# A change to a kernel

A Trainium2 kernel in Tile for eight cores. Each change is traced through the code before it is run; then its result is given, and at the end why.

## The inputs

From the reference program:

~~~python
kernel_name = 'mk_vit_tower_d1_tok_img512_r4_f4bdf6'
~~~

The reference program's inputs, by name, type and shape, before any split over the cores:

~~~text
x: bfloat16 [128, 3, 196, 196]
L0_tok_W: bfloat16 [128, 588]
L0_tok_b: bfloat16 [128]
L0_tok_token: bfloat16 [1, 128]
L0_tok_pos: bfloat16 [197, 128]
L0_attn_lambda_real: bfloat16 [128]
L0_attn_lambda_imag: bfloat16 [128]
L0_attn_B: bfloat16 [128, 128, 2]
L0_attn_C: bfloat16 [128, 128, 2]
L0_attn_D: bfloat16 [128]
L0_attn_log_step: bfloat16 [128, 1]
L0_ffn_w_gating: bfloat16 [128, 6]
L0_ffn_gamma: bfloat16 [128]
L0_ffn_w1: bfloat16 [6, 128, 512]
L0_ffn_w2: bfloat16 [6, 512, 128]
~~~

## The kernel

This version passes the check below. Parts that the changes do not touch are left out, as marked.

~~~python
import math
from concourse import bass, mybir
from concourse.replica_groups import get_cc_xor_peer_info
F32 = mybir.dt.float32
BF16 = mybir.dt.bfloat16
FP16 = mybir.dt.float16
I32 = mybir.dt.int32
ALU = mybir.AluOpType
ACT = mybir.ActivationFunctionType
AX = mybir.AxisListType
ENG = mybir.EngineType
T = 7
R = 28
NG = 4
CH = 4 * R
E = 6
WARM = 12
FR = 5
TICK, WARM_COLS = 3.41, 3300
FILL = 0.7
ONCHIP = (3,)
NB = 12
def turn(g):
    return [4 * q + s for q in range(3) for s in ((0, 2, 1, 3) if g in ONCHIP else range(4))]
def block(g, j):
    return 6 * (j % 4 // 2) + 2 * (j // 4) + j % 2 if g in ONCHIP else j
LN_EPS = 1e-5
ORDER = (
    r"2222022220222222020020020030330333<03<300333<30033<30033300330<303<0333033<0<<3<<300<<03<3333<<333=F",
    r"3==F==4=111=4F44==F4=F=F=F=4==F44F4=4=F44=44F4F4F4F44==44444=44==4444=44=4=44=44=4=4===44=444444444=",
    r"=4=45>55>5F>>>F5>55GP>>GGGPGPGPP>G55>G5PG>5>G5PGG>P>PG>PG5PG>PG5>PG5P>4GP>GG4G>>G4G>>>G4G>G>4G>G4G>G",
    r"GG>4PG>>GG6G?6>H?>?>6H?>?H>H?>?HQ>QQQHQQHQHH?>H?Q>?HHQ>QH>QHQ>HQH>QHQH>Q66HQ6H6H?QH>?6HQ>Q68Q>8H6?QQ",
    r"8H?>H?>H>>6HQ9Q68H>Q88HHQ889>88HQ9Q889>HI8QQHHHQ>H9IHIHI9HQ>IHHHH9QHQ>9QHH8H88HRI@HI89H@8II98I@8I9R8",
    r"8I99I8I9IH98RR8HR9@@H9R@@@R9RRBH@@@BH@RBBRRBCHRBCR9BRBHRBBRCRBB7CJBBCRJB7RBRJRBBRR7CCBRCRCRRC7RBRCBB",
    r"R7SCCBRCSRSBRJR7SJRBCRJSCJR7SRJCLJJRCJRRRLJRLLRRRLLMTLLMT::LLMTCLLATMLLM:;ALLTLLMMMTALLTMLLARSMLR:LS",
    r"MTALTRTSMUMSUASUMSUSMMATMTTT;MUT;TUTVVTDDVVTVMVKWVVWEKVWTWKTWWTKUTTUTKVUTVVUWKUVUVUWVKUVWVEWEWWWWTWT",
    r"NNTTWTWUVUOWVUVUWUVUVWVVWVWWWWWWWOOWWWWWWWXX",
)
def input_shard_spec():
    return {"x": (("core_a", "core_b", "hbm"), None, None, None)}
def kernel(tc, ins, outs):
    nc = tc.nc
    out = outs[0]
    V, S, PE, G, SP = nc.vector, nc.scalar, nc.tensor, nc.gpsimd, nc.sync
    x = ins["x"]
    with (
# ... lines 47 to 50 left out
        tc.tile_pool(name="dram", bufs=1, space=bass.MemoryType.DRAM) as dp,
        tc.psum_pool(name="pfr", bufs=1) as pfr,
        tc.psum_pool(name="psm", bufs=2) as psm,
    ):
        with tc.manual_schedule():
            colb = cp.tile([128, 8], BF16, name="colb")
            def pcolumn(eng, k, ap):
                eng.dma_start(out=colb[:, k:k + 1], in_=ap)
            def one_d(n):
                return ins[n].rearrange("(p o) -> p o", o=1)
            def iota_i(shape, pattern, base, mult, name):
                ti = cp.tile(shape, I32, name=name + "i")
                G.iota(ti[:], pattern, base=base, channel_multiplier=mult)
                return ti
            def iota_f(shape, pattern, base, mult, name):
                ti = iota_i(shape, pattern, base, mult, name)
                tf = cp.tile(shape, F32, name=name)
                V.tensor_copy(tf[:], ti[:])
                return tf
            frs = [pfr.tile([128, 512], F32, name=f"fr{k}") for k in range(FR)]
            pjunk = pfr.tile([128, 512], F32, name="pjunk")
            def f32v(k, w):
                return frs[k][:, 0:512 // w * w].rearrange("p (k w) -> p k w", w=w)
            def bf16v(k, w):
                return frs[k][:].bitcast(BF16)[:, 0:1024 // w * w].rearrange("p (k w) -> p k w", w=w)
            NA = T + 1
            NT = NA + R + 1
            warm = cp.tile([128, 1], F32, name="warm")
# ... lines 79 to 83 left out
            wsb = cp.tile([128, 588], BF16, name="wsb")
            SP.dma_start(out=wsb[:], in_=ins["L0_tok_W"][:, :])
            wdup = cp.tile([128, 14, 106], BF16, name="wdup")
            G.memset(wdup[:, :, 42:64], 0.0)
            pcolumn(S, 0, one_d("L0_tok_b"))
            possb = cp.tile([98, 2, 128], BF16, name="possb")
# ... lines 90 to 95 left out
            def load_images(g):
                xt = xp.tile([128, 6144], BF16, name="xt")[0:106, 0:5488].rearrange("p (b r w) -> p b r w", b=2, r=14)
                for b in range(4):
                    for c in range(3):
                        q0 = 64 * (b // 2) + 14 * c
                        (G if g == 0 and b == 3 else SP).dma_start(
                            out=xt[q0:q0 + 14, b % 2, :, :],
                            in_=x[4 * g + b, c].rearrange("(r p) w -> p r w", p=14),
                        )
                xts.append(xt)
            load_images(0)
            bsb = cp.tile([128, 128, 2], BF16, name="bsb")
            G.dma_start(out=bsb[:], in_=ins["L0_attn_B"][:, :, :])
            csb = cp.tile([128, 128, 2], BF16, name="csb")
            G.dma_start(out=csb[:], in_=ins["L0_attn_C"][:, :, :])
            pcolumn(G, 4, one_d("L0_attn_D"))
            wgs = cp.tile([128, E], BF16, name="wgs")
            G.dma_start(out=wgs[:], in_=ins["L0_ffn_w_gating"][:, :])
            pcolumn(G, 5, one_d("L0_ffn_gamma"))
            ogs = [kp.tile([128, T, 128], BF16, name=f"og{g}") for g in range(NG)]
            xds = [dp.tile([NB * 128, 130], BF16, name=f"xd{g}") for g in range(2)]
            w1 = cp.tile([128, E, 512], BF16, name="w1")
            w2 = cp.tile([128, E, 4, 128], BF16, name="w2")
# ... lines 119 to 123 left out
            junk = cp.tile([128, 512], BF16, name="junk")
            V.memset(junk[:], 0.0)
            def heat(n, cols=512):
                for _ in range(n):
                    PE.matmul(pjunk[:, 0:cols], lhsT=junk[:, 0:128], rhs=junk[:, 0:cols], start=True, stop=True)
            heat(WARM)
            ident = cp.tile([128, 128], BF16, name="ident")
            V.tensor_scalar(ident[:], dif[:], 0.0, None, ALU.is_equal)
            cent = cp.tile([128, 128], BF16, name="cent")
            G.tensor_scalar(cent[:], dif[:], 0.0, -1.0 / 128, ALU.is_equal, ALU.add)
            col = cp.tile([128, 5], F32, name="col")
# ... lines 135 to 137 left out
            hcls = cp.tile([128, 1], F32, name="hcls")
            G.tensor_add(hcls[:], ctok, cpos0)
            ltri = cp.tile([128, 128], BF16, name="ltri")
            G.tensor_scalar(ltri[:], dif[:], 0.0, None, ALU.is_gt)
            identf = cp.tile([128, 128], F32, name="identf")
            G.tensor_scalar(identf[:], dif[:], 0.0, None, ALU.is_equal)
            avg = cp.tile([128, 1], BF16, name="avg")
            G.memset(avg[:], 1.0 / 128)
            ccs = [cp.tile([128, 128], BF16, name=f"cc{k}") for k in range(2)]
            for k in range(2):
                G.tensor_copy(ccs[k][:], csb[:, :, k])
            sgn = cp.tile([128, 2, R + 1], F32, name="sgn")
            dtab = cp.tile([128, 2, 4, R + 1], F32, name="dtab")
            G.memset(dtab[:], 0.0)
            scol = cp.tile([128, 3], F32, name="scol")
# ... lines 153 to 157 left out
            wt = cp.tile([128, 14, 128], BF16, name="wt")
# ... lines 159 to 166 left out
            step = cp.tile([128, 1], F32, name="step")
            S.activation(step[:], cls_, ACT.Exp)
            th = cp.tile([128, 1], F32, name="th")
            V.tensor_mul(th[:], cim, step[:])
            dec = cp.tile([128, 1], F32, name="dec")
            V.tensor_mul(dec[:], cre, step[:])
            mag = cp.tile([128, NA], F32, name="mag")
            S.activation(mag[:], idx[:, 0:NA], ACT.Exp, scale=dec[:])
            ang = cp.tile([128, NT], F32, name="ang")
            V.tensor_scalar(ang[:], idx[:], th[:], None, ALU.mult)
            kk = cp.tile([128, NT], F32, name="kk")
# ... lines 178 to 186 left out
            sn = cp.tile([128, NT], F32, name="sn")
            S.activation(sn[:], ang[:], ACT.Sin)
            cs = cp.tile([128, NT], F32, name="cs")
# ... lines 190 to 193 left out
            pre = cp.tile([128, NA], F32, name="pre")
            V.tensor_mul(pre[:], mag[:], cs[:, 0:NA])
            pim = cp.tile([128, NA], F32, name="pim")
            V.tensor_mul(pim[:], mag[:], sn[:, 0:NA])
            ctab, stab = cs[:, NA:NT], sn[:, NA:NT]
            sc = cp.tile([128, 12], F32, name="sc")
# ... lines 200 to 206 left out
            V.scalar_tensor_tensor(t0, pim[:, 1:2], cim, t0, ALU.mult, ALU.add)
            V.scalar_tensor_tensor(t1, pim[:, 1:2], cre, t1, ALU.mult, ALU.subtract)
            V.tensor_mul(kre, t0, den)
            V.tensor_mul(kim, t1, den)
            V.tensor_scalar(nkim, kim, -1.0, None, ALU.mult)
            dg = cp.tile([128, 2, NA, 128], BF16, name="dg")
            for j in (1, 2, 3, 0, 4, 5, 6, 7):
                V.tensor_scalar(dg[:, 0, j, :], ident[:], pre[:, j:j + 1], None, ALU.mult)
                if j < 5:
                    S.activation(dg[:, 1, j, :], ident[:], ACT.Copy, scale=pim[:, j:j + 1])
                else:
                    G.tensor_scalar(dg[:, 1, j, :], ident[:], pim[:, j:j + 1], None, ALU.mult)
            heat(2)
            ppos = bf16v(2, 196)[:, 0]
            for k in range(2):
                PE.transpose(ppos[:, 98 * k:98 * k + 98], possb[:, k, :], ident[0:98, 0:98])
            heat(1)
            post = cp.tile([128, T, R], F32, name="post")
            V.tensor_scalar(post[:], ppos.rearrange("h (r i) -> h i r", i=T), cb, None, ALU.add)
            G.tensor_copy(sgn[:, 0, :], stab)
            G.tensor_scalar(sgn[:, 1, :], stab, -1.0, None, ALU.mult)
            G.tensor_scalar(dtab[:, :, :, 1:], dtab[:, :, :, 1:], mag[:, T:T + 1], None, ALU.add)
            ones = cp.tile([128, 128], BF16, name="ones")
            G.memset(ones[:], 1.0)
            one6 = cp.tile([128, E], F32, name="one6")
            G.memset(one6[:], 1.0)
            prioi = iota_i([128, T, E], [[0, T], [-1, E]], E, 0, "prio")
            thri = iota_i([128, E, T], [[0, E], [128, T]], 128, 0, "thr")
            bidxi = iota_i([1, E, E], [[1, E], [0, E]], 0, 0, "bidx")
            firsti = iota_i([128, T, E], [[0, T], [128, E]], 0, 0, "first")
            apti = iota_i([128, E], [[-128, E]], 640, 0, "apt")
            G.memset(ogs[3][:], 0.0)
            wg7 = cp.tile([128, E + 1], BF16, name="wg7")
            vmask = cp.tile([128, 8, E], BF16, name="vmask")
            gt = cp.tile([128, 2, T, 128], BF16, name="gt")
            mm = cp.tile([128, 8, 2, 128], BF16, name="mm")
            kt = cp.tile([128, T, 128], BF16, name="kt")
            iota16 = cp.tile([128, NB * 128], FP16, name="iota16")
            pcoli = iota_i([128, NB], [[128, NB]], 0, 1, "pcol")
            ohs = [cp.tile([128, 8, E], BF16, name=f"oh{g}") for g in range(NG)]
            for oh in ohs:
                G.memset(oh[:], 0.0)
            consts = {}
            for name, t_ in dict(prio=prioi, thr=thri, bidx=bidxi, pcol=pcoli, first=firsti, apt=apti).items():
                consts[name] = cp.tile(t_.shape, F32, name=name + "f")
# ... lines 252 to 254 left out
            for xd in xds:
                for k in range(2):
                    SP.dma_start(out=xd[:].rearrange("(p b) d -> p (b d)", p=128)[:, 780 * k:780 * k + 780],
                                 in_=ogs[3][:].rearrange("p i d -> p (i d)")[:, 0:780])
            HOP = 0.125
            busy = {"PE": 17.9, "V": 20.2, "S": 19.5, "G": 24.5, "SP": 37.0}
            known = {"x0": 18.7, "x1": 23.9, "x2": 34.5, "x3": 40.0}
            banks = {0: 17.0, 1: 17.0, 2: 20.2, 3: 0.0, 4: 0.0}
            now = [0.0]
            pick = [None]
            VS = ("V", "S")
            class Bank:
                idx = 0
            def at(engine, cost, after=None, name=None, take=(), drop=(), lag=0.0, needs=(), dense=1.0):
                return engine, cost, after, name, take, drop, lag, needs, dense
            def copy(o, i):
                (V.tensor_copy if pick[0] == "V" else S.copy)(o, i)
            def publish(name):
                known[name] = now[0]
# ... lines 274 to 317 left out
            def state_space():
                bb = cp.tile([128, 3, 128], BF16, name="bb")
                tmpb = cp.tile([128, 2, 128], F32, name="tmpb")
# ... lines 321 to 332 left out
                ca = cp.tile([128, 2, 128], BF16, name="ca")
                cb2 = cp.tile([128, 2, 128], BF16, name="cb2")
# ... lines 335 to 385 left out
            s0 = cp.tile([128, 2], F32, name="s0")
            HALF = ((0, 4), (4, T))
            def rsqrt(y, a, n, width, tag):
                bits = wp.tile([128, width], I32, name="bits" + tag)
# ... lines 390 to 393 left out
                for _ in range(2):
                    s_ = wp.tile([128, width], F32, name="nsq" + tag)
# ... lines 396 to 401 left out
            def chunked(name, n, pool=wp):
                t_ = pool.tile([128, T * (CH + 1)], BF16, name=name)
                return t_[:, 0:T * n].rearrange("p (i c) -> p i c", i=T)
            recvs = [kp.tile([CH, 7, T * 128], BF16, name=f"recv{g}") for g in range(NG)]
            clsd = dp.tile([1, 128], BF16, name="clsd")
            yds = [dp.tile([NB * 128, 128], BF16, name=f"yd{g}") for g in range(NG)]
            w1f = w1[:].rearrange("d e h -> d (e h)")
            w2f = w2[:].rearrange("h e c d -> h (e c d)")
            live = [{} for _ in range(NG)]
            def embed(g):
                n = CH + 1 if g == 0 else CH
                pes = [Bank(), Bank()]
                yield at("PE", 0.2, take=pes, needs=[f"x{g}"], dense=0.65)
                xv = xts[g].rearrange("p b r (a i q) -> p q i (b r a)", i=T, q=14)
                hh = live[g]["hh"] = chunked(f"hh{g}", n, kp)
                for q in range(14):
                    if q:
                        yield at("PE", 0.2, after=[], dense=0.65)
                    for h in range(2):
                        lo_, hi_ = 64 * h, 64 * h + 42
                        PE.matmul(
                            frs[pes[h].idx][:, 0:392].rearrange("p (i s) -> p i s", i=T),
                            lhsT=wt[lo_:hi_, q, :], rhs=xv[lo_:hi_, q, :, :],
                            start=(q == 0), stop=(q == 13),
                        )
                for h in range(2):
                    yield at("V", 0.48, drop=[pes[h]])
                    V.tensor_tensor(
                        hh[:, :, 56 * h:56 * h + 56].rearrange("p i (b r) -> p i b r", b=2),
                        frs[pes[h].idx][:, 0:392].rearrange("p (i b r) -> p i b r", i=T, b=2),
                        post[:].unsqueeze(2).to_broadcast([128, T, 2, R]),
                        ALU.add,
                    )
                if g == 0:
                    yield at("V", 0.07)
                    V.tensor_copy(hh[:, :, CH], hcls[:].to_broadcast([128, T]))
                publish(f"emb{g}")
            def variances(n, pv, sq):
                for i in range(T):
                    PE.matmul(pv[0:n, i:i + 1], lhsT=sq[:, i, :], rhs=avg[:], start=True, stop=True)
            def squares(g, n, src, tag, keep):
                sq = live[g]["sq"] = chunked("sq", n)
                bs = [Bank(), Bank()]
                for k, (lo_, hi_) in enumerate(HALF):
                    yield at("PE", 0.23, take=[bs[k]], name=f"pc{tag}{k}")
                    PE.matmul(f32v(bs[k].idx, 128)[:, 0:hi_ - lo_, 0:n], lhsT=cent[:], rhs=src[:, lo_:hi_, :],
                              start=True, stop=True)
                for k, (lo_, hi_) in enumerate(HALF):
                    pc = f32v(bs[k].idx, 128)[:, 0:hi_ - lo_, 0:n]
                    yield at("S", 0.42, after=[f"pc{tag}{k}"], drop=[bs[k]] if keep is None else [], name=f"sq{tag}{k}")
                    S.activation(sq[:, lo_:hi_, :], pc, ACT.Square)
                    if keep is not None:
                        yield at(VS, 0.48, after=[f"pc{tag}{k}"], drop=[bs[k]], name="keep")
                        copy(keep[:, lo_:hi_, :], pc)
            def front(g):
                n = CH + 1 if g == 0 else CH
                hh = live[g]["hh"]
                sm = live[g]["sm"] = psm.tile([128, 512], F32, name="sm", tag="sm")
# ... lines 460 to 466 left out
                rsb = wp.tile([128, T], BF16, name="rsb")
                va = wp.tile([128, T], F32, name="va")
                yield at("V", 0.07)
                V.tensor_scalar(va[0:n], pva[0:n], LN_EPS, None, ALU.add)
                rs = wp.tile([128, T], F32, name="rs")
# ... lines 472 to 500 left out
                et = wp.tile([128, 2, 4, R + 1], F32, name="et")
                t2 = wp.tile([128, 2, 4, R], F32, name="t2")
                yield at("V", 0.14, after=[], needs=["s0"])
                for k in range(2):
                    V.tensor_copy(et[:, k, :, 0], s0[:, k:k + 1].to_broadcast([128, 4]))
                yield at("V", 0.3, after=["pE"])
                V.tensor_mul(et[:].rearrange("p k b r -> p (k b) r")[:, :, 1:], pE.rearrange("p k (b r) -> p (k b) r", b=4),
                             ctab[:, 1:].unsqueeze(1).to_broadcast([128, 8, R]))
                yield at("V", 0.37, after=["pE"])
                for k in range(2):
                    V.tensor_mul(t2[:, k], pEv[:, 1 - k], sgn[:, k, 1:].unsqueeze(1).to_broadcast([128, 4, R]))
                yield at("V", 0.3)
                V.tensor_add(et[:, :, :, 1:], et[:, :, :, 1:], t2[:])
                z = wp.tile([128, 2, 4, R + 1], F32, name="z")
# ... lines 515 to 517 left out
                st = wp.tile([128, 2, 4, R], BF16, name="st")
                t3 = wp.tile([128, 2, 4, R], F32, name="t2")
                t4 = wp.tile([128, 2, 4, R], F32, name="t4")
                yield at("V", 0.3)
                V.tensor_mul(t3[:].rearrange("p k b r -> p (k b) r"), z[:].rearrange("p k b r -> p (k b) r")[:, :, 0:R],
                             ctab[:, 0:R].unsqueeze(1).to_broadcast([128, 8, R]))
                yield at("V", 0.37, after=["z"])
                for k in range(2):
                    V.tensor_mul(t4[:, k], z[:, 1 - k, :, 0:R], sgn[:, 1 - k, 0:R].unsqueeze(1).to_broadcast([128, 4, R]))
                yield at("V", 0.3, name="st")
                V.tensor_add(st[:], t3[:], t4[:])
                h2 = live[g]["h2"] = chunked("h2", n)
                bs = [Bank(), Bank()]
                for w, (lo_, hi_) in enumerate(HALF):
                    yield at("PE", (0.6, 1.05)[w], take=[bs[w]], after=["pE"], needs=["ss"], name=f"kt{w}")
                    py = f32v(bs[w].idx, 128)
                    PE.matmul(py[:, 0:hi_ - lo_, 0:n], lhsT=kt[:, 0, :], rhs=u[:, lo_:hi_, :], start=True, stop=False)
                    for j in range(1, hi_):
                        a0 = max(lo_, j)
                        PE.matmul(py[:, a0 - lo_:hi_ - lo_, 0:CH], lhsT=kt[:, j, :], rhs=u[:, a0 - j:hi_ - j, 0:CH],
                                  start=False, stop=False)
                for w, (lo_, hi_) in enumerate(HALF):
                    py = f32v(bs[w].idx, 128)
                    yield at("PE", (0.47, 0.36)[w], after=["st", f"kt{w}"], name=f"mm{w}")
                    for i in range(lo_, hi_):
                        for k in range(2):
                            PE.matmul(py[:, i - lo_, 0:CH], lhsT=mm[:, i, k, :],
                                      rhs=st[:, k].rearrange("p b r -> p (b r)"),
                                      start=False, stop=(i == hi_ - 1 and k == 1))
                    yield at("V", 0.5, drop=[bs[w]], after=[f"mm{w}"])
                    V.tensor_tensor(h2[:, lo_:hi_, :], py[:, 0:hi_ - lo_, 0:n], hh[:, lo_:hi_, :], ALU.add)
                publish(f"scanned{g}")
            def rows(g):
                n = CH + 1 if g == 0 else CH
                L = live[g]
                h2, sm = L["h2"], L["sm"]
                prio, thr, bidx = consts["prio"], consts["thr"], consts["bidx"]
                pL = sm[:, 16:72].rearrange("p (i e) -> p i e", i=T)
                pK = sm[:, 72:120].rearrange("p (i e) -> p i e", i=8)
                yield at("PE", 0.4, name="h2", dense=0.06)
                for i in range(T):
                    PE.matmul(pL[0:n, i, 0:E + 1], lhsT=h2[:, i, :], rhs=wg7[:], start=True, stop=True)
                yield from squares(g, n, h2, "b", None)
                vb = Bank()
                yield at("PE", 0.4, take=[vb], after=["sqb0", "sqb1"], name="pvb", dense=0.05)
                pvb = frs[vb.idx][:, 0:T]
                variances(n, pvb, L["sq"])
                ar = wp.tile([128, 2, T], F32, name="ar")
# ... lines 566 to 569 left out
                lg = wp.tile([128, T, E + 1], F32, name="lg")
# ... lines 571 to 573 left out
                xn = L["xn"] = wp.tile([128, T, 130], BF16, name="xn")
# ... lines 575 to 583 left out
                m1 = wp.tile([128, T], F32, name="m1")
                yield at("V", 0.11, after=["lg"], name="m1")
                V.tensor_reduce(m1[0:n], l6, AX.X, ALU.max)
                w_ = wp.tile([128, T, E], F32, name="w_")
# ... lines 588 to 591 left out
                wm = wp.tile([128, T], F32, name="wm")
# ... lines 593 to 598 left out
                if g == 0:
                    ohm = cp.tile([128, 8, E], BF16, name="ohm")
# ... lines 601 to 609 left out
                ae = wp.tile([128, T, E], F32, name="ae")
                yield at("V", 0.11, after=["oh"])
                V.tensor_mul(ae[0:n], first[0:n], oh[0:n, 0:T, :])
                ar_ = wp.tile([128, T], F32, name="ar_")
                yield at("V", 0.11)
                V.tensor_reduce(ar_[0:n], ae[0:n], AX.X, ALU.add)
                rr = wp.tile([128, 2, T], F32, name="rr")
                r1, r2 = rr[:, 0, :], rr[:, 1, :]
                yield from rsqrt(rr[0:n].rearrange("p k i -> p (k i)"), ar[0:n].rearrange("p k i -> p (k i)"), n, 2 * T, "b")
                nmr = wp.tile([128, T], F32, name="nmr")
# ... lines 620 to 623 left out
                cmp_ = wp.tile([128, E, T], F32, name="cmp_")
                yield at("V", 0.11, after=["pK"])
                V.tensor_tensor(cmp_[0:n], pK[0:n, T, :].unsqueeze(2).to_broadcast([n, E, T]), thr[0:n], ALU.is_gt)
                nb = wp.tile([128, E], F32, name="nb")
                yield at("V", 0.11)
                V.tensor_reduce(nb[0:n], cmp_[0:n], AX.X, ALU.add)
                cum = wp.tile([128, E], F32, name="cum")
# ... lines 631 to 634 left out
                dlt = wp.tile([128, E], F32, name="dlt")
                yield at("V", 0.07)
                V.scalar_tensor_tensor(dlt[0:n], nb[0:n], 128.0, apt[0:n], ALU.mult, ALU.add)
                dst = wp.tile([128, T, E], F32, name="dst")
# ... lines 639 to 646 left out
                dsf = L["dsf"] = wp.tile([128, T], F32, name="dsf")
                yield at("V", 0.11)
                V.tensor_reduce(dsf[0:n], dst[0:n], AX.X, ALU.add)
                yield at("V", 0.07, name="dsf")
                V.tensor_add(dsf[0:n], dsf[0:n], ar_[0:n])
                publish(f"dsf{g}")
                cb_ = wp.tile([1, E, E], F32, name="cb_")
                if g not in ONCHIP:
                    dsi = L["dsi"] = kp.tile([128, T], I32, name=f"dsi{g}")
                    yield at("V", 0.07, name="dsi")
                    V.tensor_copy(dsi[0:n], dsf[0:n])
                for k, (lo_, hi_) in enumerate(HALF):
                    for i in range(lo_, hi_):
                        yield at(VS, (0.22, 0.39), after=["nmr", f"h2t{k}"], name=f"xn{i}",
                                 needs=[f"sent{g - 2}"] if g > 1 else [])
                        if pick[0] == "V":
                            V.tensor_scalar(xn[0:n, i, 0:128], og[0:n, i, :], r2[0:n, i:i + 1], nmr[0:n, i:i + 1],
                                            ALU.mult, ALU.add)
                        else:
                            S.activation(xn[0:n, i, 0:128], og[0:n, i, :], ACT.Identity, bias=nmr[0:n, i:i + 1],
                                         scale=r2[0:n, i:i + 1])
                publish(f"xn{g}")
                yield at("V", 0.12, after=["dsf"])
                V.tensor_tensor(cb_[:], bidx[:], cum[0:1].unsqueeze(1).to_broadcast([1, E, E]), ALU.is_ge)
                eb = wp.tile([1, E], F32, name="eb")
                yield at("V", 0.12)
                V.tensor_reduce(eb[:], cb_[:], AX.X, ALU.add)
                ebi = L["ebi"] = kp.tile([1, E], I32, name=f"ebi{g}")
                yield at("V", 0.07)
# ... lines 676 to 679 left out
                xd = xds[g % 2]
                sent = []
                for i in range(T):
                    k = n if i == T - 1 else CH
                    yield at("G", 0.96, after=["dsi", f"xn{i}"], needs=[f"gate{g}"] + ([f"loaded{g - 2}"] if g > 1 else []), name="sent")
                    d = G.indirect_dma_start(
                        out=xd[:], out_offset=bass.IndirectOffsetOnAxis(ap=dsi[0:k, i:i + 1], axis=0),
                        in_=xn[0:k, i, :], in_offset=None)
                    for e in sent:
                        tc.declare_no_dep(d.ins, e.ins, reason="the rows of one group's scatters are distinct")
                    sent.append(d)
                publish(f"sent{g}")
            def gates(g):
                n = CH + 1 if g == 0 else CH
                L = live[g]
                lg, m1, r1 = L["lg"], L["m1"], L["r1"]
                l6 = lg[0:n, :, 0:E]
                msk = wp.tile([128, T, E], F32, name="msk")
                yield at("V", 0.11)
                V.scalar_tensor_tensor(msk[0:n], ohs[g][0:n, 0:T, :], -1e30, l6, ALU.mult, ALU.add)
                yield at("V", 0.11)
                V.tensor_reduce(lg[0:n, :, E], msk[0:n], AX.X, ALU.max)
                dd = wp.tile([128, T, E + 1], F32, name="dd")
                yield at("V", 0.12)
                V.tensor_tensor(dd[0:n], lg[0:n], m1[0:n].unsqueeze(2).to_broadcast([n, T, E + 1]), ALU.subtract)
                yield at("V", 0.12)
                V.tensor_tensor(dd[0:n], dd[0:n], r1[0:n].unsqueeze(2).to_broadcast([n, T, E + 1]), ALU.mult)
                tn = wp.tile([128, T, E + 1], F32, name="tn")
                yield at("S", 0.13)
                S.activation(tn[0:n], dd[0:n], ACT.Tanh, scale=-0.5)
                dn = wp.tile([128, T, E + 1], F32, name="dn")
                yield at("V", 0.1)
                V.tensor_scalar(dn[0:n], tn[0:n], 1.0, None, ALU.add)
                yield at("V", 0.38)
                V.reciprocal(dn[0:n], dn[0:n])
                yield at("V", 0.1)
                V.tensor_scalar(tn[0:n], tn[0:n], -1.0, 1.0, ALU.mult, ALU.add)
                yield at("V", 0.12)
                V.tensor_mul(tn[0:n], tn[0:n], dn[0:n])
                gz = wp.tile([128, T], F32, name="gz")
                yield at("V", 0.11)
                V.tensor_reduce(gz[0:n], tn[0:n, :, 0:E], AX.X, ALU.add)
                gate = wp.tile([128, T], F32, name="gate")
                yield at("V", 0.08)
                V.scalar_tensor_tensor(gate[0:n], gz[0:n], 1e-9, tn[0:n, :, E], ALU.mult, ALU.add)
                yield at("V", 0.07)
                V.tensor_scalar(gate[0:n], gate[0:n], 1.0, None, ALU.add)
                L["gate"] = gate
                yield at("V", 0.11)
                V.reciprocal(gate[0:n], gate[0:n])
                if g not in ONCHIP:
                    hl = [L["xn"][0:n, :, k] for k in (128, 129)]
                    yield at("V", 0.07, needs=[f"sent{g - 2}"] if g > 1 else [])
                    V.tensor_copy(hl[0], gate[0:n])
                    yield at("V", 0.07)
                    V.tensor_tensor(hl[1], gate[0:n], hl[0], ALU.subtract)
                publish(f"gate{g}")
            def load(g):
                L = live[g]
                L["xT"], L["xb"], L["gc"] = [], [], []
                for b4 in range(NB // 4):
                    yield at("SP", 0.6, after=[], lag=3.8 if b4 == 0 else 2.2, name=f"xb{b4}")
                    xb = wp.tile([128, 4, 130], BF16, name=f"xb{b4}")
                    L["xb"].append(xb)
                    SP.dma_start(out=xb[:], in_=xds[g % 2][512 * b4:512 * b4 + 512, :].rearrange("(b p) d -> p b d", p=128))
                publish(f"loaded{g}")
                for b4 in range(NB // 4):
                    gc = wp.tile([128, 4], F32, name=f"gc{b4}")
                    L["gc"].append(gc)
                    yield at("V", 0.08, after=[f"xb{b4}"])
                    V.tensor_tensor(gc[:], L["xb"][b4][:, :, 128], L["xb"][b4][:, :, 129], ALU.add)
                    p = Bank()
                    yield at("PE", 0.27, take=[p], after=[f"xb{b4}"])
                    px = bf16v(p.idx, 128)[:, 0:4]
                    for b in range(4):
                        PE.transpose(px[:, b, :], L["xb"][b4][:, b, 0:128], ident[:])
                    xT = wp.tile([128, 4, 128], BF16, name=f"xT{b4}")
                    L["xT"].append(xT)
                    yield at(VS, (0.35, 0.48), drop=[p])
                    copy(xT[:], px)
                    publish(f"xT{g}.{b4}")
            def dispatch(g):
                L = live[g]
                L["xT"] = []
                L["PT"] = []
                Ps = [xp.tile([128, 6144], BF16, name="xt")[0:CH, :].rearrange("p (i s) -> p i s", i=4) for _ in range(2)]
# ... lines 766 to 770 left out
                for b4 in range(3):
# ... lines 772 to 775 left out
                    xT = wp.tile([128, 4, 128], BF16, name=f"xT{b4}")
# ... lines 777 to 782 left out
            def places(g):
                L = live[g]
                dstr = wp.tile([128, T, CH], FP16, name="dstr")
                lohi = wp.tile([128, 2, T], BF16, name="lohi")
                dsi = wp.tile([128, T], I32, name="dsi_")
# ... lines 788 to 805 left out
                for k in range(2):
                    for b in range(6):
                        yield at("V", 0.33, after=["dstr0", "dstr1"], needs=[f"dispatched{g}"] if k else [])
                        if b == 0:
                            PT = xp.tile([128, 6144], BF16, name="xt")[:, 0:6 * T * CH].rearrange(
# ... lines 811 to 814 left out
            def hidden(g):
                L = live[g]
# ... lines 817 to 822 left out
                for m, j in enumerate(turn(g)):
# ... lines 824 to 829 left out
                    hd = L["hd"][j] = wp.tile([128, 4, 128], BF16, name=f"hd{m % 4}")
# ... lines 831 to 834 left out
            def back(g):
                L = live[g]
# ... lines 837 to 840 left out
                for b4 in range(NB // 4):
# ... lines 842 to 850 left out
                    yb = wp.tile([128, 4, 128], BF16, name="yb")
# ... lines 852 to 884 left out
            def gather(g):
                n = CH + 1 if g == 0 else CH
                for i in range(T):
                    k = n if i == T - 1 else CH
                    yield at("G", 0.96, after=[], lag=2.0)
                    G.indirect_dma_start(
                        out=ogs[g][0:k, i, :], out_offset=None, in_=yds[g][:],
                        in_offset=bass.IndirectOffsetOnAxis(ap=live[g]["dsi"][0:k, i:i + 1], axis=0),
                        compute_op=ALU.add)
                publish(f"og{g}")
            def leave(g):
                yield at("G", 0.5)
                if g == 0:
                    links[0].wait_entry_barrier(synchronizes=[r_[:] for r_ in recvs])
                yield at("SP", 1.6, after=[])
                exchange(links[0], [g], [g] if g == NG - 1 else [])
                publish(f"sentout{g}")
                if g == 0:
                    yield at("SP", 0.4, lag=2.0)
                    SP.dma_start(out=clsd[:], in_=ogs[g][CH:CH + 1, T - 1, :])
                    yield at("SP", 0.4)
                    SP.dma_start(out=out[:, 0, :], in_=clsd[:].to_broadcast([128, 128]))
            def arrive(g):
                yield at("-", 0.0, lag=5.5)
                yield at("G", 0.3)
                yield at("SP", 1.6)
                exchange(links[0], [], [g])
                publish(f"in{g}")
            links = []
            def parts(g):
                return HALF if g == NG - 1 else ((0, T),)
            def exchange(cc, sends, takes):
                for arm in tc.SwitchCoreId([ENG.Pool, ENG.SP], n=128):
                    r = arm.logical % 8
                    if r:
                        peer = get_cc_xor_peer_info(arm.logical, r)
                        for g in sends:
                            for k, (lo_, hi_) in enumerate(parts(g)):
                                cc.remote_dma(recvs[g][:, r - 1, 128 * lo_:128 * hi_],
                                              ogs[g][0:CH, lo_:hi_, :].rearrange("p i d -> p (i d)"),
                                              remote_sem=cc.sems[g + k], pid=peer.peer_pid,
                                              routing_id=peer.peer_routing_id, dma_engine_mask=peer.peer_dma_mask)
                        continue
                    inc = sum(get_cc_xor_peer_info(arm.logical + q, q).peer_dma_mask.bit_count() for q in range(1, 8))
                    def dst(g, b):
                        return out[4 * g + b:128:16, 1:197, :].rearrange("k (c i) d -> c k (i d)", i=T)
                    for g in sends:
                        for b in range(4):
                            SP.dma_start(out=dst(g, b)[:, 0, :], in_=ogs[g][R * b:R * b + R].rearrange("p i d -> p (i d)"))
                    for g in takes:
                        for k, (lo_, hi_) in enumerate(parts(g)):
                            cols = slice(128 * lo_, 128 * hi_)
                            cc.wait_inc(cc.sems[g + k], inc, acquire=[recvs[g][:, :, cols]])
                            for b in range(4):
                                SP.dma_start(out=dst(g, b)[:, 1:8, cols], in_=recvs[g][R * b:R * b + R, :, cols])
            def late():
                yield at("V", 0.93, after=[])
                V.tensor_scalar(w1[:], w1[:], cgam, None, ALU.mult)
                publish("w1")
                big = xp.tile([128, 6144], BF16, name="xt")[:, 0:2 * NB * 128].bitcast(I32)
                yield at("G", 1.4, after=[])
                G.iota(big, [[1, NB * 128]], base=0, channel_multiplier=0)
                yield at("G", 1.4)
                G.tensor_copy(iota16[:], big)
                publish("iota16")
            with tc.collective(replica_groups=[list(range(8))], shared_outs=[r[:] for r in recvs], sems=NG + 1) as cc:
                links.append(cc)
                jobs = [("set-up", -1, state_space(), [])]
                jobs.append(("late", 0, late(), ["emb1", "ss"]))
                for g in range(NG):
                    def before(name, k=1):
                        return [f"{name}{g - k}"] if g >= k else []
# ... lines 957 to 973 left out
def valid_mask(nc, m):
    nc.gpsimd.memset(m[:], 1.0)
    nc.gpsimd.affine_select(out=m[:, 0:T - 1, :], in_=m[:, 0:T - 1, :], pattern=[[0, T - 1], [0, E]],
                            compare_op=ALU.is_gt, fill=0.0, base=CH, channel_multiplier=-1)
~~~

## The check

Each version is built for the chip and then run in the instruction-level simulator with its race detector on. The run must end, and the outputs must be finite and agree with the reference within bounds. A version can fail by a data race, a semaphore race, a deadlock, NaN or inf, wrong values, a read of memory that it has not written, or a refusal by the build. The simulator fills memory that was never written with NaN and refuses most reads of bytes that still belong to an earlier tile. Tile gives a tile its slot at its first write; tiles of one tag take their slots in the order in which the code first writes them, while other ready work may be reordered; a deadlock over slots is found when the kernel is built.

## Change 1, to the kernel above

~~~diff
--- before.py
+++ after.py
@@ -18,6 +18,8 @@
 FR = 5
 TICK, WARM_COLS = 3.41, 3300
 FILL = 0.7
+ADD = (0, 1, 2, 3)
+POOL = (0, 1)
 ONCHIP = (3,)
 NB = 12
 def turn(g):
@@ -26,15 +28,15 @@
     return 6 * (j % 4 // 2) + 2 * (j // 4) + j % 2 if g in ONCHIP else j
 LN_EPS = 1e-5
 ORDER = (
-    r"2222022220222222020020020030330333<03<300333<30033<30033300330<303<0333033<0<<3<<300<<03<3333<<333=F",
-    r"3==F==4=111=4F44==F4=F=F=F=4==F44F4=4=F44=44F4F4F4F44==44444=44==4444=44=4=44=44=4=4===44=444444444=",
-    r"=4=45>55>5F>>>F5>55GP>>GGGPGPGPP>G55>G5PG>5>G5PGG>P>PG>PG5PG>PG5>PG5P>4GP>GG4G>>G4G>>>G4G>G>4G>G4G>G",
-    r"GG>4PG>>GG6G?6>H?>?>6H?>?H>H?>?HQ>QQQHQQHQHH?>H?Q>?HHQ>QH>QHQ>HQH>QHQH>Q66HQ6H6H?QH>?6HQ>Q68Q>8H6?QQ",
-    r"8H?>H?>H>>6HQ9Q68H>Q88HHQ889>88HQ9Q889>HI8QQHHHQ>H9IHIHI9HQ>IHHHH9QHQ>9QHH8H88HRI@HI89H@8II98I@8I9R8",
-    r"8I99I8I9IH98RR8HR9@@H9R@@@R9RRBH@@@BH@RBBRRBCHRBCR9BRBHRBBRCRBB7CJBBCRJB7RBRJRBBRR7CCBRCRCRRC7RBRCBB",
-    r"R7SCCBRCSRSBRJR7SJRBCRJSCJR7SRJCLJJRCJRRRLJRLLRRRLLMTLLMT::LLMTCLLATMLLM:;ALLTLLMMMTALLTMLLARSMLR:LS",
-    r"MTALTRTSMUMSUASUMSUSMMATMTTT;MUT;TUTVVTDDVVTVMVKWVVWEKVWTWKTWWTKUTTUTKVUTVVUWKUVUVUWVKUVWVEWEWWWWTWT",
-    r"NNTTWTWUVUOWVUVUWUVUVWVVWVWWWWWWWOOWWWWWWWXX",
+    r"222202222022222220220020023003330033<0<300333<30033<30<<<3033300330<3<03<0333033<0<<3<<300<033<333<1",
+    r"3=33===3FFF==3F4F4=144=F=4F=F=F=4==1F=4F444==F44=44F4F==F4=F4F=4=F4P=44=PP4=PP44P=PPP4==PP4P4==444=4",
+    r"4545445445=454P4=5=45G444P44P54454=G45P5G4=G>5G54>GP5G5>>PG5G>5GG5>G5GG4>>G>>>>GG>G4GG>G4>GG>>4>>>G>",
+    r"G4>G>>G4>G>4G>GGG>G>6>>?>GG6?>>G?>6>?>G?Q>?H>>?QQQH?>QQ>H?H>Q?>H?>Q>>H?Q>?Q66HQ?HHHQ6?66HH?68Q?6H?6Q",
+    r"?H8Q688QHQ>88HQ>H9Q8Q9HQHH>>>>QQHH>HH9Q8Q>88HQ88H9Q>88HQ88Q>88HQQ8H9Q@HHIHI@HIHQIH@IH8IQQ98I9HIQ99IQ",
+    r"9HIRHIHI8HHHHHIHHRH88@H@I8HRIHI@RH@@9BR@BH99@B@BH@9B99HB9RBHBR9RRRBBRCBHBRBBRHCBRBRCRBB9R7JRCBRRRJC7",
+    r"BJRBBRRCCB7RBRCRBRCR7CRRSRSRSRC7SRSRSRCCCCCJSJR7SJCJJSL7JCLJSJRLSRLRSJLLMSRLLSRMRLLRMRLCRM:R:LMLLART",
+    r"LLLLRATMMM;LM:TMATLLLMALLTMMMLTAM:MTTTMATTUTMUTAUUTUTT;UTT;TTTVMKUVUKTVVUTTUTKTUVVUTVUKVUTVVTKVVTVVU",
+    r"KWVUVUTWUKWUVWUVWDDEWVVWVEVEWVVNWVWNWWWWWOWWWWWWWWWWWWOWOWWWWWWWXX",
 )
 def input_shard_spec():
     return {"x": (("core_a", "core_b", "hbm"), None, None, None)}
@@ -223,6 +225,8 @@
             heat(1)
             post = cp.tile([128, T, R], F32, name="post")
             V.tensor_scalar(post[:], ppos.rearrange("h (r i) -> h i r", i=T), cb, None, ALU.add)
+            posb = cp.tile([128, T, R], BF16, name="posb")
+            V.tensor_copy(posb[:], ppos.rearrange("h (r i) -> h i r", i=T))
             G.tensor_copy(sgn[:, 0, :], stab)
             G.tensor_scalar(sgn[:, 1, :], stab, -1.0, None, ALU.mult)
             G.tensor_scalar(dtab[:, :, :, 1:], dtab[:, :, :, 1:], mag[:, T:T + 1], None, ALU.add)
@@ -230,6 +234,8 @@
             G.memset(ones[:], 1.0)
             one6 = cp.tile([128, E], F32, name="one6")
             G.memset(one6[:], 1.0)
+            ones7 = cp.tile([128, T], F32, name="ones7")
+            G.memset(ones7[:], 1.0)
             prioi = iota_i([128, T, E], [[0, T], [-1, E]], E, 0, "prio")
             thri = iota_i([128, E, T], [[0, E], [128, T]], 128, 0, "thr")
             bidxi = iota_i([1, E, E], [[1, E], [0, E]], 0, 0, "bidx")
@@ -257,7 +263,7 @@
                     SP.dma_start(out=xd[:].rearrange("(p b) d -> p (b d)", p=128)[:, 780 * k:780 * k + 780],
                                  in_=ogs[3][:].rearrange("p i d -> p (i d)")[:, 0:780])
             HOP = 0.125
-            busy = {"PE": 17.9, "V": 20.2, "S": 19.5, "G": 24.5, "SP": 37.0}
+            busy = {"PE": 17.9, "V": 20.4, "S": 19.5, "G": 24.5, "SP": 37.0}
             known = {"x0": 18.7, "x1": 23.9, "x2": 34.5, "x3": 40.0}
             banks = {0: 17.0, 1: 17.0, 2: 20.2, 3: 0.0, 4: 0.0}
             now = [0.0]
@@ -422,10 +428,24 @@
                         PE.matmul(
                             frs[pes[h].idx][:, 0:392].rearrange("p (i s) -> p i s", i=T),
                             lhsT=wt[lo_:hi_, q, :], rhs=xv[lo_:hi_, q, :, :],
-                            start=(q == 0), stop=(q == 13),
+                            start=(q == 0), stop=(q == 13 and g not in ADD),
                         )
+                if g in ADD:
+                    yield at("PE", 0.42, after=[], name="pos")
+                    for h in range(2):
+                        PE.matmul(frs[pes[h].idx][:, 0:392].rearrange("p (i b r) -> p i b r", i=T, b=2), lhsT=ident[:],
+                                  rhs=posb[:].unsqueeze(2).to_broadcast([128, T, 2, R]), start=False, stop=True)
                 for h in range(2):
-                    yield at("V", 0.48, drop=[pes[h]])
+                    if g in ADD:
+                        yield at(VS, (0.46, 0.45), drop=[pes[h]], after=["pos"], name=f"hh{h}")
+                        o_ = hh[:, :, 56 * h:56 * h + 56]
+                        i_ = frs[pes[h].idx][:, 0:392].rearrange("p (i c) -> p i c", i=T)
+                        if pick[0] == "V":
+                            V.tensor_scalar(o_, i_, cb, None, ALU.add)
+                        else:
+                            S.activation(o_, i_, ACT.Identity, bias=cb)
+                        continue
+                    yield at("V", 0.48, drop=[pes[h]], name=f"hh{h}")
                     V.tensor_tensor(
                         hh[:, :, 56 * h:56 * h + 56].rearrange("p i (b r) -> p i b r", b=2),
                         frs[pes[h].idx][:, 0:392].rearrange("p (i b r) -> p i b r", i=T, b=2),
@@ -433,8 +453,9 @@
                         ALU.add,
                     )
                 if g == 0:
-                    yield at("V", 0.07)
+                    yield at("V", 0.07, name="hhc")
                     V.tensor_copy(hh[:, :, CH], hcls[:].to_broadcast([128, T]))
+                yield at("-", 0.0, after=["hh0", "hh1"] + (["hhc"] if g == 0 else []))
                 publish(f"emb{g}")
             def variances(n, pv, sq):
                 for i in range(T):
@@ -518,20 +539,22 @@
                 st = wp.tile([128, 2, 4, R], BF16, name="st")
                 t3 = wp.tile([128, 2, 4, R], F32, name="t2")
                 t4 = wp.tile([128, 2, 4, R], F32, name="t4")
-                yield at("V", 0.3)
+                yield at("V", 0.3, name="t3")
                 V.tensor_mul(t3[:].rearrange("p k b r -> p (k b) r"), z[:].rearrange("p k b r -> p (k b) r")[:, :, 0:R],
                              ctab[:, 0:R].unsqueeze(1).to_broadcast([128, 8, R]))
-                yield at("V", 0.37, after=["z"])
+                yield at("G" if g in POOL else "V", 0.37, after=["z"], name="t4")
                 for k in range(2):
-                    V.tensor_mul(t4[:, k], z[:, 1 - k, :, 0:R], sgn[:, 1 - k, 0:R].unsqueeze(1).to_broadcast([128, 4, R]))
-                yield at("V", 0.3, name="st")
+                    (G if g in POOL else V).tensor_mul(t4[:, k], z[:, 1 - k, :, 0:R], sgn[:, 1 - k, 0:R].unsqueeze(1).to_broadcast([128, 4, R]))
+                yield at("V", 0.3, after=["t3", "t4"], name="st")
                 V.tensor_add(st[:], t3[:], t4[:])
                 h2 = live[g]["h2"] = chunked("h2", n)
                 bs = [Bank(), Bank()]
                 for w, (lo_, hi_) in enumerate(HALF):
-                    yield at("PE", (0.6, 1.05)[w], take=[bs[w]], after=["pE"], needs=["ss"], name=f"kt{w}")
+                    yield at("PE", (0.6, 1.05)[w] + (0.2 if g in ADD else 0.0), take=[bs[w]], after=["pE"], needs=["ss"], name=f"kt{w}")
                     py = f32v(bs[w].idx, 128)
                     PE.matmul(py[:, 0:hi_ - lo_, 0:n], lhsT=kt[:, 0, :], rhs=u[:, lo_:hi_, :], start=True, stop=False)
+                    if g in ADD:
+                        PE.matmul(py[:, 0:hi_ - lo_, 0:n], lhsT=ident[:], rhs=hh[:, lo_:hi_, :], start=False, stop=False)
                     for j in range(1, hi_):
                         a0 = max(lo_, j)
                         PE.matmul(py[:, a0 - lo_:hi_ - lo_, 0:CH], lhsT=kt[:, j, :], rhs=u[:, a0 - j:hi_ - j, 0:CH],
@@ -544,8 +567,13 @@
                             PE.matmul(py[:, i - lo_, 0:CH], lhsT=mm[:, i, k, :],
                                       rhs=st[:, k].rearrange("p b r -> p (b r)"),
                                       start=False, stop=(i == hi_ - 1 and k == 1))
-                    yield at("V", 0.5, drop=[bs[w]], after=[f"mm{w}"])
-                    V.tensor_tensor(h2[:, lo_:hi_, :], py[:, 0:hi_ - lo_, 0:n], hh[:, lo_:hi_, :], ALU.add)
+                    if g in ADD:
+                        yield at(VS, 0.48, drop=[bs[w]], after=[f"mm{w}"], name=f"h2{w}")
+                        copy(h2[:, lo_:hi_, :], py[:, 0:hi_ - lo_, 0:n])
+                    else:
+                        yield at("V", 0.5, drop=[bs[w]], after=[f"mm{w}"], name=f"h2{w}")
+                        V.tensor_tensor(h2[:, lo_:hi_, :], py[:, 0:hi_ - lo_, 0:n], hh[:, lo_:hi_, :], ALU.add)
+                yield at("-", 0.0, after=["h20", "h21"])
                 publish(f"scanned{g}")
             def rows(g):
                 n = CH + 1 if g == 0 else CH
@@ -657,11 +685,11 @@
                     V.tensor_copy(dsi[0:n], dsf[0:n])
                 for k, (lo_, hi_) in enumerate(HALF):
                     for i in range(lo_, hi_):
-                        yield at(VS, (0.22, 0.39), after=["nmr", f"h2t{k}"], name=f"xn{i}",
+                        yield at(("V", "S", "G") if g in POOL else VS, (0.22, 0.39, 0.57), after=["nmr", f"h2t{k}"], name=f"xn{i}",
                                  needs=[f"sent{g - 2}"] if g > 1 else [])
-                        if pick[0] == "V":
-                            V.tensor_scalar(xn[0:n, i, 0:128], og[0:n, i, :], r2[0:n, i:i + 1], nmr[0:n, i:i + 1],
-                                            ALU.mult, ALU.add)
+                        if pick[0] != "S":
+                            (V if pick[0] == "V" else G).tensor_scalar(xn[0:n, i, 0:128], og[0:n, i, :], r2[0:n, i:i + 1],
+                                                                       nmr[0:n, i:i + 1], ALU.mult, ALU.add)
                         else:
                             S.activation(xn[0:n, i, 0:128], og[0:n, i, :], ACT.Identity, bias=nmr[0:n, i:i + 1],
                                          scale=r2[0:n, i:i + 1])
@@ -694,45 +722,73 @@
                 L = live[g]
                 lg, m1, r1 = L["lg"], L["m1"], L["r1"]
                 l6 = lg[0:n, :, 0:E]
+                eng, X = ("G", G) if g in POOL else ("V", V)
+                slow = 0.1 if g in POOL else 0.0
                 msk = wp.tile([128, T, E], F32, name="msk")
-                yield at("V", 0.11)
-                V.scalar_tensor_tensor(msk[0:n], ohs[g][0:n, 0:T, :], -1e30, l6, ALU.mult, ALU.add)
-                yield at("V", 0.11)
-                V.tensor_reduce(lg[0:n, :, E], msk[0:n], AX.X, ALU.max)
+                yield at(eng, 0.11 + slow)
+                X.tensor_scalar(msk[0:n], ohs[g][0:n, 0:T, :], -1e30, None, ALU.mult)
+                yield at(eng, 0.11 + slow)
+                X.tensor_tensor(msk[0:n], msk[0:n], l6, ALU.add)
+                yield at(eng, 0.11 + slow)
+                if g in POOL:
+                    for w in (3, 1):
+                        if w == 1:
+                            yield at(eng, 0.18)
+                            X.tensor_tensor(msk[0:n, :, 0:1], msk[0:n, :, 0:1], msk[0:n, :, 2:3], ALU.max)
+                            yield at(eng, 0.18)
+                            X.tensor_tensor(lg[0:n, :, E:E + 1], msk[0:n, :, 0:1], msk[0:n, :, 1:2], ALU.max)
+                        else:
+                            X.tensor_tensor(msk[0:n, :, 0:w], msk[0:n, :, 0:w], msk[0:n, :, w:2 * w], ALU.max)
+                else:
+                    V.tensor_reduce(lg[0:n, :, E], msk[0:n], AX.X, ALU.max)
                 dd = wp.tile([128, T, E + 1], F32, name="dd")
-                yield at("V", 0.12)
-                V.tensor_tensor(dd[0:n], lg[0:n], m1[0:n].unsqueeze(2).to_broadcast([n, T, E + 1]), ALU.subtract)
-                yield at("V", 0.12)
-                V.tensor_tensor(dd[0:n], dd[0:n], r1[0:n].unsqueeze(2).to_broadcast([n, T, E + 1]), ALU.mult)
+                yield at(eng, 0.12 + slow)
+                X.tensor_tensor(dd[0:n], lg[0:n], m1[0:n].unsqueeze(2).to_broadcast([n, T, E + 1]), ALU.subtract)
+                yield at(eng, 0.12 + slow)
+                X.tensor_tensor(dd[0:n], dd[0:n], r1[0:n].unsqueeze(2).to_broadcast([n, T, E + 1]), ALU.mult)
                 tn = wp.tile([128, T, E + 1], F32, name="tn")
                 yield at("S", 0.13)
                 S.activation(tn[0:n], dd[0:n], ACT.Tanh, scale=-0.5)
                 dn = wp.tile([128, T, E + 1], F32, name="dn")
-                yield at("V", 0.1)
-                V.tensor_scalar(dn[0:n], tn[0:n], 1.0, None, ALU.add)
-                yield at("V", 0.38)
-                V.reciprocal(dn[0:n], dn[0:n])
-                yield at("V", 0.1)
-                V.tensor_scalar(tn[0:n], tn[0:n], -1.0, 1.0, ALU.mult, ALU.add)
-                yield at("V", 0.12)
-                V.tensor_mul(tn[0:n], tn[0:n], dn[0:n])
-                gz = wp.tile([128, T], F32, name="gz")
-                yield at("V", 0.11)
-                V.tensor_reduce(gz[0:n], tn[0:n, :, 0:E], AX.X, ALU.add)
+                yield at(eng, 0.1 + slow)
+                X.tensor_scalar(dn[0:n], tn[0:n], 1.0, None, ALU.add)
+                yield at(eng, 0.1 + slow)
+                X.tensor_scalar(tn[0:n], tn[0:n], -1.0, 1.0, ALU.mult, ALU.add)
+                if g in POOL:
+                    yield at(eng, 0.3)
+                    X.tensor_tensor(tn[0:n], tn[0:n], dn[0:n], ALU.divide)
+                else:
+                    yield at("V", 0.38)
+                    V.reciprocal(dn[0:n], dn[0:n])
+                    yield at("V", 0.12)
+                    V.tensor_mul(tn[0:n], tn[0:n], dn[0:n])
+                gz = wp.tile([128, T, 3], F32, name="gz")
+                yield at(eng, 0.11 + slow)
+                if g in POOL:
+                    X.tensor_tensor(gz[0:n], tn[0:n, :, 0:3], tn[0:n, :, 3:6], ALU.add)
+                    yield at(eng, 0.18)
+                    X.tensor_tensor(gz[0:n, :, 0], gz[0:n, :, 0], gz[0:n, :, 1], ALU.add)
+                    yield at(eng, 0.18)
+                    X.tensor_tensor(gz[0:n, :, 0], gz[0:n, :, 0], gz[0:n, :, 2], ALU.add)
+                else:
+                    V.tensor_reduce(gz[0:n, :, 0], tn[0:n, :, 0:E], AX.X, ALU.add)
                 gate = wp.tile([128, T], F32, name="gate")
-                yield at("V", 0.08)
-                V.scalar_tensor_tensor(gate[0:n], gz[0:n], 1e-9, tn[0:n, :, E], ALU.mult, ALU.add)
-                yield at("V", 0.07)
-                V.tensor_scalar(gate[0:n], gate[0:n], 1.0, None, ALU.add)
+                yield at(eng, 0.07 + slow)
+                X.tensor_scalar(gate[0:n], gz[0:n, :, 0], 1e-9, 1.0, ALU.mult, ALU.add)
+                yield at(eng, 0.07 + slow)
+                X.tensor_tensor(gate[0:n], gate[0:n], tn[0:n, :, E], ALU.add)
                 L["gate"] = gate
-                yield at("V", 0.11)
-                V.reciprocal(gate[0:n], gate[0:n])
+                yield at(eng, 0.11 + slow)
+                if g in POOL:
+                    X.tensor_tensor(gate[0:n], ones7[0:n], gate[0:n], ALU.divide)
+                else:
+                    V.reciprocal(gate[0:n], gate[0:n])
                 if g not in ONCHIP:
                     hl = [L["xn"][0:n, :, k] for k in (128, 129)]
-                    yield at("V", 0.07, needs=[f"sent{g - 2}"] if g > 1 else [])
-                    V.tensor_copy(hl[0], gate[0:n])
-                    yield at("V", 0.07)
-                    V.tensor_tensor(hl[1], gate[0:n], hl[0], ALU.subtract)
+                    yield at(eng, 0.07 + slow, needs=[f"sent{g - 2}"] if g > 1 else [])
+                    X.tensor_copy(hl[0], gate[0:n])
+                    yield at(eng, 0.07 + slow)
+                    X.tensor_tensor(hl[1], gate[0:n], hl[0], ALU.subtract)
                 publish(f"gate{g}")
             def load(g):
                 L = live[g]
@@ -938,8 +994,8 @@
                             for b in range(4):
                                 SP.dma_start(out=dst(g, b)[:, 1:8, cols], in_=recvs[g][R * b:R * b + R, :, cols])
             def late():
-                yield at("V", 0.93, after=[])
-                V.tensor_scalar(w1[:], w1[:], cgam, None, ALU.mult)
+                yield at("G", 4.0, after=[])
+                G.tensor_scalar(w1[:], w1[:], cgam, None, ALU.mult)
                 publish("w1")
                 big = xp.tile([128, 6144], BF16, name="xt")[:, 0:2 * NB * 128].bitcast(I32)
                 yield at("G", 1.4, after=[])
~~~

### Trace

1. Hunks in the diff's order.
 - `ADD` and `POOL` are new. `ORDER` is replaced.
 - `posb`, BF16 [128,7,28], is a second read of `ppos` (bank `frs[2]`).
 - `ones7`, F32 [128,7], is added. `busy["V"]` becomes 20.4.
 - `embed`: the position is added by a matmul into the two `pes` banks. The evacuation is on V or S, with bias `cb`. A "-" step precedes `emb{g}`.
 - `front`: `t4` moves to G for groups 0 and 1. `hh` is added by a matmul into the `bs` banks. `h2` becomes a copy. A "-" step is added.
 - `rows`: `xn` may be made on G.
 - `gates`: G for groups 0 and 1, with split operations; `gz` becomes [128,7,3].
 - `late`: the `w1` scaling moves to G.

2. Does `ORDER` still have one character per step? The old string is 8·100+44 = 844.
 - `embed` gains "pos" and "-" for four groups, +8. `front` gains "-" four times, +4.
 - `gates` on G: the mask and maximum go from 2 to 5 steps, reciprocal plus multiply go from 2 to 1, and the sum goes from 1 to 3. That is +4 for each of two groups, +8. `gates` on V: one split, +1 twice, +2.
 - The total is +22, hence 866. The new last line has 66 characters after eight lines of 100: 866. The counts agree.
 - `<` fits `embed(1)`: its steps are 1 + 13 + 1 + 2 + 1 = 18. The first line holds 18 `<`, and the first `1` (`late`, which needs `emb1`) follows the eighteenth.
 - The function `run` is left out. The printed three-way tuple has the form of the existing `VS` with a cost tuple.

3. Who writes `posb` before PE reads it? `V.tensor_copy(posb[:], ppos.rearrange(...))` follows the transposes and precedes every `embed`. Both V reads of `ppos` come before the next user of bank 2 in the code, and the dependency is through the tile `frs[2]`. Closed.

4. Is the accumulation in `embed` intact?
 - At q=0, `start` clears the bank of `pes[h]`; at q=1..12 the products add; at q=13 `stop` is false. The matmul with `ident[:]` then has `start=False, stop=True` over the same 392 columns. On trn2 those bits are set, so it adds, as the Trainium skill's PSUM page describes. The stop flag has no effect on hardware.
 - The index order agrees: the earlier output is `p (i s)` with s = (b r a), 2·14·2 = 56. The new one is `p (i b r)` with b=2 and r=28. Position row `r` is 0..27 within each image, the same broadcast as the old `post[:].unsqueeze(2)`.
 - K rises from 42 rows (at 0 or 64) to 128 in the same bank. Could two row tiles write one bank at once? The full-height matmul includes the rows of both halves, so it is not a disjoint row tile beside an in-flight half. The TensorE page states that matmuls start and complete in program order. Closed.

5. Is the bias counted once? `post` includes `cb`; `posb` does not. The ADD arm adds `cb` once, by `V.tensor_scalar(o_, i_, cb, ...)` or by `ACT.Identity, bias=cb`. `hh` columns 0..111 are filled in two halves of 56. Column 112 for g=0 still comes from `hcls`. All four groups are in `ADD`, so `post` merely goes unread.

6. The new `hh` matmul in `front`: for w=0 it covers `py[:, 0:4, 0:n]`, for w=1 `py[:, 0:3, 0:n]`. `kt[:, 0, :]` with `start=True` writes exactly these columns first. The identity matmul then adds `hh[:, lo_:hi_, :]`, which includes column 112 for g=0. The residual is thus added once, before `kt` for j≥1 and `mm`. `copy(h2..., py...)` runs after `mm{w}` and no longer adds `hh`. Operands are BF16 on both sides; 4·113 = 452 columns fit in one bank. S and V may both read PSUM. Correct.

7. Does any G instruction touch PSUM? `t4` takes `z`, a `wp` tile, and `sgn`, a `cp` tile. `gates` takes `lg`, `m1`, `r1`, `ohs`, `tn`, `dn` and `xn`, all SBUF. `xn` on G reads `og`; its binding is left out, but `ogs[g]` is a `kp` SBUF tile that the later accumulating gather uses. `w1` is SBUF. Pointer scalars on G already occur with `pim[:, j:j + 1]`. The fused three-operand form is gone from the G path, and `tensor_reduce` stays on V. Whether G accepts `divide` is not stated by the Trainium skill. Nothing printed shows a refusal.

8. The maximum on G: first `msk[0:3] = max(msk[0:3], msk[3:6])`, next `msk[0] = max(msk[0], msk[2])`, last `lg[E] = max(msk[0], msk[1])`. Elements 0..5 are all included. With `oh` 1 the product is -1e30, with 0 it is a zero, and `l6` is added afterwards: the same mask as before.
 - Could the consecutive Pool operations read stale bytes? Each reads and writes the same partitions, so the same Q7 core owns both. Closed by the tile dependencies, which the framework orders by semaphores.

9. The quotient: dn = t+1, t becomes 1−t, then (1−t)/(1+t). `dd` is at most about zero, so t is not negative, and the denominator is at least about 1.
 - The sum: `gz` = t[0:3]+t[3:6], three values, all written for `0:n` before slots 0, 1 and 2 are added. The gate is 1 + 1e-9·gz + t[E], inverted by `ones7 / gate`; `ones7` is set by memset. Values remain finite and within rounding of the old form.

10. Does G now close a cycle? The risk is `big` in `late`: G would stand at its `iota` while V's `st` waits for `t4`, behind it on G. The second `1` comes after five of `embed(2)`'s steps, so `big` must not need the end of `embed(2)`. The depth of `xp` is left out. The job's own need, `emb1`, fits a slot released by image 1, whose 18 steps all precede the first `1`. The old order also issued `big` before `embed(2)` ended, though with `t4` on V. No printed line makes the cycle; this stays a residual risk.

11. Slots of other tags: `t3` still shares the tag `t2`, and `t4` is first written after `z`. `st` reads both, with `after=["t3", "t4"]`. G writes `t4` and V reads it: a cross-engine dependency that the framework orders by semaphores. Growth of `cp` is 392 + 28 bytes plus padding, small.

12. `w1` on G: scaled in place by `cgam`, then `publish("w1")`. Its readers come after in the job order and see a tile dependency.

13. Weighing: the bank groups, index orders and arithmetic close, and the step count matches `ORDER` exactly. The riskiest new access is G's `t4` behind `big`; the line that points to its closing is `("late", 0, late(), ["emb1", "ss"])`. Next is `divide` on G. The forecast is that the version passes, with a residue on slots and on Pool's operations.

Verdict before the run: it passes the check (chance of passing: 79 in 100).

### Result

The version was refused by the build.

~~~text
AssertionError: tensor_tensor on nc.gpsimd: max with in0 dt.float32, in1 dt.float32 and out dt.float32 has no Pool-engine datapath: with a floating-point out the Pool engine runs only pow, or add, subtract and mult on floating-point inputs (neuron-cc: NCC_IBIR766 "the Pool engine only supports pow/add/subtract/mult for float TensorTensor", or NCC_IXCG966 / NCC_IXCG083 when in0 is a 32- or 64-bit integer); use nc.vector.tensor_tensor
~~~

## Trying a fix

The message names a `tensor_tensor` on `nc.gpsimd` with `max`, F32 inputs and an F32 output: a floating-point output there allows only pow, add, subtract and mult. In `gates`, `POOL` makes `X` the Pool engine for groups 0 and 1. The first `max` reached is the `w = 3` one on `msk`; two more follow at `w = 1`. Step 8 checked their arithmetic, not their engine. The same rule covers both `ALU.divide` lines, on `tn` and on `gate`, which the build had not reached. If `ORDER` is kept, a repair can take these five operations off Pool, but must not alter the step count behind it. V offers `max`, and the other arm's `reciprocal` and `tensor_mul` replace the divisions. The allowed adds, subtracts and multiplies stay on G. `ones7` then has no reader.

~~~diff
--- before.py
+++ after.py
@@ -235,6 +235,4 @@
             one6 = cp.tile([128, E], F32, name="one6")
             G.memset(one6[:], 1.0)
-            ones7 = cp.tile([128, T], F32, name="ones7")
-            G.memset(ones7[:], 1.0)
             prioi = iota_i([128, T, E], [[0, T], [-1, E]], E, 0, "prio")
             thri = iota_i([128, E, T], [[0, E], [128, T]], 128, 0, "thr")
@@ -730,14 +728,14 @@
                 yield at(eng, 0.11 + slow)
                 X.tensor_tensor(msk[0:n], msk[0:n], l6, ALU.add)
-                yield at(eng, 0.11 + slow)
+                yield at("V", 0.11)
                 if g in POOL:
                     for w in (3, 1):
                         if w == 1:
-                            yield at(eng, 0.18)
-                            X.tensor_tensor(msk[0:n, :, 0:1], msk[0:n, :, 0:1], msk[0:n, :, 2:3], ALU.max)
-                            yield at(eng, 0.18)
-                            X.tensor_tensor(lg[0:n, :, E:E + 1], msk[0:n, :, 0:1], msk[0:n, :, 1:2], ALU.max)
+                            yield at("V", 0.08)
+                            V.tensor_tensor(msk[0:n, :, 0:1], msk[0:n, :, 0:1], msk[0:n, :, 2:3], ALU.max)
+                            yield at("V", 0.08)
+                            V.tensor_tensor(lg[0:n, :, E:E + 1], msk[0:n, :, 0:1], msk[0:n, :, 1:2], ALU.max)
                         else:
-                            X.tensor_tensor(msk[0:n, :, 0:w], msk[0:n, :, 0:w], msk[0:n, :, w:2 * w], ALU.max)
+                            V.tensor_tensor(msk[0:n, :, 0:w], msk[0:n, :, 0:w], msk[0:n, :, w:2 * w], ALU.max)
                 else:
                     V.tensor_reduce(lg[0:n, :, E], msk[0:n], AX.X, ALU.max)
@@ -756,6 +754,7 @@
                 X.tensor_scalar(tn[0:n], tn[0:n], -1.0, 1.0, ALU.mult, ALU.add)
                 if g in POOL:
-                    yield at(eng, 0.3)
-                    X.tensor_tensor(tn[0:n], tn[0:n], dn[0:n], ALU.divide)
+                    yield at("V", 0.5)
+                    V.reciprocal(dn[0:n], dn[0:n])
+                    V.tensor_mul(tn[0:n], tn[0:n], dn[0:n])
                 else:
                     yield at("V", 0.38)
@@ -779,9 +778,6 @@
                 X.tensor_tensor(gate[0:n], gate[0:n], tn[0:n, :, E], ALU.add)
                 L["gate"] = gate
-                yield at(eng, 0.11 + slow)
-                if g in POOL:
-                    X.tensor_tensor(gate[0:n], ones7[0:n], gate[0:n], ALU.divide)
-                else:
-                    V.reciprocal(gate[0:n], gate[0:n])
+                yield at("V", 0.11)
+                V.reciprocal(gate[0:n], gate[0:n])
                 if g not in ONCHIP:
                     hl = [L["xn"][0:n, :, k] for k in (128, 129)]
~~~

No `max` or `divide` is left on G; its other `tensor_tensor` calls in `gates` are add and subtract. Every replaced step keeps one `yield`, with reciprocal and multiply sharing one, so `ORDER` still matches at 866. The new V and G crossings follow program order and get their semaphores from tile dependencies. Changed costs may shift engine or bank picks in the left-out `run`. The `big` slot and another hidden refusal remain the main risks. Chance of passing: 77 in 100.

The patched version passed the check.

The pass confirms that the patch cures the fault: no max or divide stays on Pool in `gates`. It was not run on a chip, and the single replacements were not tested apart. It gives up Pool's share of five operations and adds V and G crossings. The forecast calls G's other `tensor_tensor` calls in `gates` add and subtract; the `dd` line with `r1` also uses `ALU.mult`, which is allowed.

## Why change 1 failed

The rule comes from the build's own message: for a floating-point output, the Pool engine has a `tensor_tensor` datapath only for pow, or for add, subtract and mult on floating-point inputs. The operands here are in SBUF, and that did not help. Before the change `gates` ran its maximum as `V.tensor_reduce` and its quotients through `V.reciprocal`, so the list was never tested there. The divides were not reached in the failing build; their refusal follows from the rule and was not run.

On a chip. The build refuses this version, so no program exists and nothing reaches a chip.

The trace in hindsight. Step 8 went through the three max calls for coverage of elements 0..5, for the mask and for the ownership of partitions. Whether Pool can run max was not asked. Step 7 tested the Pool operands for PSUM and noted the pointer scalars, the fused form and `tensor_reduce`, but did not list max. It did doubt `divide`, found that "Nothing printed shows a refusal", and step 13 carried it as a residue. Step 13's forecast of a pass was wrong, and its ranking put `t4` behind `big` ahead of Pool's operations.

The printed code gave a hint. The earlier kernel's Pool `tensor_scalar` and `tensor_add` calls use add, mult and comparisons, while the maximum and the reciprocal stood on V. Five small Pool steps in place of the two V instructions of the mask and maximum called for a check of each operation.

Step 9 worked out both quotients as arithmetic, which does not show that Pool can run them. The count of 866 in step 2 holds, and the patched version keeps it, since each step it replaces still has one `yield`. The mask's multiply and add, the `dd` operations and the sums stay on G there and passed the check, so moving `gates` work to Pool was not wrong in itself.

To carry over. When elementwise work moves from the Vector engine to Pool, check the ALU operation of each `tensor_tensor` with a floating-point output against Pool's list: pow, or add, subtract and mult on floating-point inputs. Check this besides its operands' memory.
